# Pairwise three-way channel cross attention with output projection and normalisation

A Trainium2 kernel in raw Bass, and a series of changes to it. Each change is traced through the code, then its result is given.

The kernel takes 32 samples of two [128, 1024] inputs in 16 pairs and runs a three-stage software pipeline over them: `front` builds Gram matrices, `middle` turns them into attention and combined weights, and `back` applies the weights and normalises. SP loads and stores, PE transposes and multiplies, ACT copies PSUM to SBUF and makes high parts, DVE makes low parts and does softmax and statistics, and Pool makes the `xy_lo` parts and half of the attention blocks. Each engine runs its own copy of one schedule, through `steps` on every engine but SP, which writes it out with the last two full steps after its loop: two opening steps, a `Fori` loop holding two full steps, and two drain steps. Buffers are fixed SBUF and PSUM tensors, with four input and result slots. All cross-engine order, and the same-engine write-to-read order on DVE, comes from counted semaphores that are never reset.

## The inputs

The reference program's inputs, by name, type and shape:

~~~text
x: float32 [32, 128, 1024]
ctx_4096: float32 [32, 128, 1024]
L0_xattn_wq_rgb: float32 [128, 128]
L0_xattn_wk_rgb: float32 [128, 128]
L0_xattn_wv_rgb: float32 [128, 128]
L0_xattn_wq_point: float32 [128, 128]
L0_xattn_wk_point: float32 [128, 128]
L0_xattn_wv_point: float32 [128, 128]
L0_xattn_proj_r2p: float32 [128, 128]
L0_xattn_proj_p2r: float32 [128, 128]
L1_xattn_Wq: float32 [128, 128]
L1_xattn_bq: float32 [128]
L1_xattn_Wk: float32 [128, 128]
L1_xattn_bk: float32 [128]
L1_xattn_Wv: float32 [128, 128]
L1_xattn_bv: float32 [128]
L1_xattn_Wo: float32 [128, 128]
L1_xattn_bo: float32 [128]
L1_xattn_gn_w: float32 [128]
L1_xattn_gn_b: float32 [128]
~~~

## The kernel

This version passes the check below.

~~~python
import concourse.bass as bass
from concourse import mybir
from concourse.alu_op_type import AluOpType as ALU
from contextlib import ExitStack
B, C, N, H = 32, 128, 1024, 8
EPS = 1e-5
PAIRS = B // 2
CH = N // C
HC = CH // 2
HALF = N // 2
QUADS = 4
W32 = 32
PIECES = 4
NEG = -1e30
WNAMES = ["kpT", "qpT", "kT", "qrT", "krT", "qT", "vp", "vr", "oT", "ppT", "prT", "v", "bk_rows", "bq_rows"]
VNAMES = ["bq", "bo", "gn_w", "gn_b"]
def cross_attention_pair_kernel(nc, x, y, weights, vectors, quad_rows, consts, out):
    f32, f32r = mybir.dt.float32, mybir.dt.float32r
    ACT = mybir.ActivationFunctionType
    AX = mybir.AxisListType
    ctx = ExitStack()
    with ctx:
        def sb(name, shape, dt=f32):
            return ctx.enter_context(nc.sbuf_tensor(name, shape, dt))
        def pb(name, shape):
            return ctx.enter_context(nc.psum_tensor(name, shape, f32))
        def sem(name):
            return ctx.enter_context(nc.semaphore(name))
        wt = sb("wt", [C, len(WNAMES), C])
        vec = sb("vec", [C, len(VNAMES)])
        quad = sb("quad", [C, 2, W32])
        bk32, bv32 = quad[:, 0, :], quad[:, 1, :]
        cst = sb("cst", [C, 2 * C + W32 + 8])
        ident = cst[:, 0:C]
        mean_w = cst[:, C:2 * C]
        other_head = cst[:, 2 * C:2 * C + W32]
        k0 = 2 * C + W32
        zero_eps = cst[:, k0:k0 + 4]
        neg_half = cst[:, k0 + 4:k0 + 6]
        eps2 = cst[:, k0 + 6:k0 + 8]
        def w(name):
            return wt[:, WNAMES.index(name), :]
        def col(name):
            k = VNAMES.index(name)
            return vec[:, k:k + 1]
        nbq = sb("nbq", [C, 1])
        mask6 = sb("mask6", [C, 6, W32])
        raw = [sb(f"raw{n}", [C, 2, N]) for n in range(4)]
        y_blocks = [sb(f"y_blocks{n}", [C, QUADS, N // QUADS]) for n in range(4)]
        xy_hi = [sb(f"xy_hi{n}", [C, 2, N], f32r) for n in range(4)]
        xy_lo = [sb(f"xy_lo{n}", [C, 2, N], f32r) for n in range(4)]
        t_hi = [sb(f"t_hi{n}", [C, CH, 2 * C + 2], f32r) for n in range(2)]
        t_lo = [sb(f"t_lo{n}", [C, CH, 2 * C], f32r) for n in range(2)]
        gram = sb("gram", [C, 2, 2 * C + 2])
        u12 = sb("u12", [C, 2, 2, C])
        u3 = sb("u3", [C, 2, C])
        sk = sb("sk", [C, 2, C])
        sc_m = sb("sc_m", [C, 6, W32])
        sc_d = sb("sc_d", [C, 6, W32])
        probs = sb("probs", [C, 6, W32])
        smax = sb("smax", [C, 6])
        ssum = sb("ssum", [C, 6])
        sinv = sb("sinv", [C, 6])
        attn = sb("attn", [C, 6, C])
        abv_m = sb("abv_m", [C, 2, W32])
        abv_s = sb("abv_s", [C, 2])
        abv = sb("abv", [C, 2])
        z = sb("z", [C, 3, 2, C])
        nmat = sb("nmat", [C, 3, 2, C])
        cshift = [sb(f"cshift{n}", [C, 2]) for n in range(2)]
        pq_hi = [sb(f"pq_hi{n}", [C, 2, 2, C], f32r) for n in range(2)]
        pq_lo = [sb(f"pq_lo{n}", [C, 2, 2, C], f32r) for n in range(2)]
        gate = sb("gate", [1, 8])
        hstat = sb("hstat", [C, 2, 2, 6])
        pstat = sb("pstat", [C, 2, 2])
        mom = sb("mom", [C, 2, 2])
        gmom = sb("gmom", [C, 2, 2])
        musq = sb("musq", [C, 2])
        vraw = sb("vraw", [C, 2])
        var = sb("var", [C, 2])
        rstd = sb("rstd", [C, 2])
        cmu = sb("cmu", [C, 2])
        cms = sb("cms", [C, 2])
        nscale = sb("nscale", [C, 2])
        nbias = sb("nbias", [C, 2])
        res = [sb(f"res{n}", [C, N]) for n in range(4)]
        tpx = pb("tpx", [C, HC, C])
        tpy = pb("tpy", [C, HC, C])
        gacc = pb("gacc", [C, HALF])
        mid0 = pb("mid0", [C, HALF])
        mid1 = pb("mid1", [C, HALF])
        stat = pb("stat", [C, HALF])
        oacc = [pb(f"oacc{n}", [C, HALF]) for n in range(2)]
        consts_in = sem("consts_in")
        weights_in = sem("weights_in")
        x_in = [sem(f"x_in{n}") for n in range(4)]
        y_in = [sem(f"y_in{n}") for n in range(4)]
        blocks_in = [sem(f"blocks_in{n}") for n in range(4)]
        stored = [sem(f"stored{n}") for n in range(4)]
        prepared = sem("prepared")
        attn_zero = sem("attn_zero")
        ones_set = sem("ones_set")
        x_transposed = sem("x_transposed")
        y_transposed = sem("y_transposed")
        xhi_ready = sem("xhi_ready")
        yhi_ready = sem("yhi_ready")
        xlo_ready = sem("xlo_ready")
        ylo_ready = sem("ylo_ready")
        gram_done = sem("gram_done")
        gram_ready = sem("gram_ready")
        u12_done = sem("u12_done")
        u3_done = sem("u3_done")
        u12_ready = sem("u12_ready")
        u3_ready = sem("u3_ready")
        sk_ready = sem("sk_ready")
        scores_done = sem("scores_done")
        masked = sem("masked")
        max_ready = sem("max_ready")
        shifted = sem("shifted")
        exp_ready = sem("exp_ready")
        sum_ready = sem("sum_ready")
        inv_ready = sem("inv_ready")
        attn01_ready = sem("attn01_ready")
        attn23_ready = sem("attn23_ready")
        abv_step = sem("abv_step")
        abv_ready = sem("abv_ready")
        z_done = sem("z_done")
        z12_ready = sem("z12_ready")
        z3_ready = sem("z3_ready")
        m12_done = sem("m12_done")
        m3_done = sem("m3_done")
        wo_abv_done = sem("wo_abv_done")
        n_ready = sem("n_ready")
        c_ready = sem("c_ready")
        pq_done = sem("pq_done")
        pqhi_ready = sem("pqhi_ready")
        pqlo_ready = sem("pqlo_ready")
        split_hi = sem("split_hi")
        split_lo = sem("split_lo")
        o_done = sem("o_done")
        o_out = sem("o_out")
        hstat_ready = sem("hstat_ready")
        pstat_ready = sem("pstat_ready")
        mean_ready = sem("mean_ready")
        meansq_ready = sem("meansq_ready")
        mom_ready = sem("mom_ready")
        stat_done = sem("stat_done")
        gmom_ready = sem("gmom_ready")
        musq_ready = sem("musq_ready")
        vraw_ready = sem("vraw_ready")
        var_ready = sem("var_ready")
        rstd_ready = sem("rstd_ready")
        nscale_ready = sem("nscale_ready")
        cms_ready = sem("cms_ready")
        norm_ready = sem("norm_ready")
        normed = sem("normed")
        last_normed = sem("last_normed")
        def steps(eng, step):
            step(0, 0, True, False, False)
            step(0, 1, True, True, False)
            with eng.Fori(1, PAIRS // 2) as i:
                step(i, 0, True, True, True)
                step(i, 1, True, True, True)
            step(PAIRS // 2, 0, False, True, True)
            step(PAIRS // 2, 1, False, False, True)
        block = ctx.enter_context(nc.Block())
        @block.sync
        def _(sp):
            def load_x(h, n):
                sp.dma_start(raw[n][:, 0, :], x[4 * h + n]).then_inc(x_in[n], 16)
            def load_y_blocks(h, n):
                blocks = y[4 * h + n].rearrange("(i c) (a m) -> i a c m", c=W32, a=QUADS)
                for i in range(QUADS):
                    sp.dma_start(y_blocks[n][:, i, :], blocks[i]).then_inc(blocks_in[n], 16)
            def load_y(h, n):
                sp.dma_start(raw[n][:, 1, :], y[4 * h + n]).then_inc(y_in[n], 16)
            load_x(0, 0)
            sp.dma_start(cst[:, :], consts).then_inc(consts_in, 16)
            load_y_blocks(0, 0)
            load_x(0, 1)
            load_y_blocks(0, 1)
            load_y(0, 0)
            sp.dma_start(vec[:, :], vectors).then_inc(weights_in, 16)
            sp.dma_start(quad[:, :, :], quad_rows).then_inc(weights_in, 16)
            sp.dma_start(wt[:, :, :], weights).then_inc(weights_in, 16)
            load_x(0, 2)
            load_y_blocks(0, 2)
            load_y(0, 1)
            load_x(0, 3)
            load_y_blocks(0, 3)
            load_y(0, 2)
            load_y(0, 3)
            def step(h, u, front, middle, back, refill=True):
                for b in range(2):
                    n = 4 * h + 2 * u + b
                    if front and refill:
                        sp.wait_ge(split_hi, 2 * n + 2)
                        sp.wait_ge(split_lo, 2 * n + 2)
                        sp.wait_ge(x_transposed, 2 * n + 2)
                        sp.wait_ge(y_transposed, 2 * n + 2)
                        load_x(h + 1, 2 * u + b)
                        load_y_blocks(h + 1, 2 * u + b)
                        load_y(h + 1, 2 * u + b)
                for b in range(2):
                    q = 4 * h + 2 * u + b - 4
                    if back:
                        if middle or b == 0:
                            sp.wait_ge(normed, q + 3)
                        else:
                            sp.wait_ge(last_normed, 1)
                        sp.dma_start(out[q], res[2 * u + b][:, :]).then_inc(stored[2 * u + b], 16)
            step(0, 0, True, False, False)
            step(0, 1, True, True, False)
            with sp.Fori(1, PAIRS // 2 - 1) as i:
                step(i, 0, True, True, True)
                step(i, 1, True, True, True)
            last = PAIRS // 2 - 1
            step(last, 0, True, True, True, refill=False)
            step(last, 1, True, True, True, refill=False)
            step(last + 1, 0, False, True, True)
            step(last + 1, 1, False, False, True)
            for n in range(4):
                sp.wait_ge(stored[n], 16 * (B // 4 + 1))
        @block.tensor
        def _(pe):
            pe.wait_ge(consts_in, 16)
            pe.wait_ge(ones_set, 2)
            def x_transpose(h, u, b, i):
                slot = 2 * u + b
                t = 2 * (4 * h + slot) + i
                if i == 0:
                    pe.wait_ge(x_in[slot], 16 * (h + 1))
                if not (isinstance(t, int) and t < 1):
                    pe.wait_ge(xlo_ready, t)
                chunks = raw[slot][:, 0, :].rearrange("c (r m) -> c m r", m=CH)
                for c in range(HC):
                    mm = pe.transpose(tpx[:, c, :], chunks[:, HC * i + c], ident)
                mm.then_inc(x_transposed, 1)
            def gram_quarter(h, u, b, k):
                n = 4 * h + 2 * u + b
                pe.wait_ge(xlo_ready, 2 * n + k // 2 + 1)
                pe.wait_ge(ylo_ready, 2 * n + k // 2 + 1)
                if k == 0 and not (isinstance(n, int) and n < 1):
                    pe.wait_ge(gram_ready, n)
                for c in range(2 * k, 2 * k + 2):
                    yhi, ylo = t_hi[b][:, c, C:2 * C], t_lo[b][:, c, C:2 * C]
                    pe.matmul(gacc[:, 0:2 * C + 2], yhi, t_hi[b][:, c, :], start=(c == 0), stop=False)
                    pe.matmul(gacc[:, 0:2 * C], yhi, t_lo[b][:, c, :], start=False, stop=False,
                              skip_group_check=True)
                    mm = pe.matmul(gacc[:, 0:2 * C + 2], ylo, t_hi[b][:, c, :], start=False,
                                   stop=(c == CH - 1))
                if k == 3:
                    mm.then_inc(gram_done, 1)
            def out_half(h, u, b, half):
                slot = 2 * u + b
                n = 4 * h + slot
                if half == 0:
                    if b == 0:
                        pe.wait_ge(pqhi_ready, 2 * h + u + 1)
                    pe.wait_ge(split_hi, 2 * n + 2)
                    pe.wait_ge(split_lo, 2 * n + 2)
                pe.wait_ge(o_out, 2 * n + 1 + half)
                cols = slice(half * HALF, (half + 1) * HALF)
                for s in range(2):
                    whi = pq_hi[u][:, b, s, :]
                    pe.matmul(oacc[half][:, :], whi, xy_hi[slot][:, s, cols], start=(s == 0), stop=False)
                    pe.matmul(oacc[half][:, :], whi, xy_lo[slot][:, s, cols], start=False, stop=False)
                if half == 0 and b == 0:
                    pe.wait_ge(pqlo_ready, 2 * h + u + 1)
                for s in range(2):
                    mm = pe.matmul(oacc[half][:, :], pq_lo[u][:, b, s, :], xy_hi[slot][:, s, cols],
                                   start=False, stop=(s == 1))
                mm.then_inc(o_done, 1)
            def group_moments(p):
                pe.wait_ge(mom_ready, p + 1)
                pe.matmul(stat[:, 0:4], mean_w, mom[:, :, :], start=True, stop=True).then_inc(stat_done, 1)
            def u_products(p):
                if isinstance(p, int) and p == 0:
                    pe.wait_ge(weights_in, 48)
                    pe.wait_ge(prepared, 6)
                pe.wait_ge(gram_ready, 2 * p + 2)
                if not (isinstance(p, int) and p < 1):
                    pe.wait_ge(pqlo_ready, p)
                    pe.wait_ge(c_ready, p)
                for a in range(2):
                    mm = pe.matmul(mid0[:, a * 2 * C:(a + 1) * 2 * C], gram[:, a, 0:C], wt[:, 0:2, :],
                                   start=True, stop=True)
                mm.then_inc(u12_done, 1)
                for a in range(2):
                    mm = pe.matmul(mid1[:, a * C:(a + 1) * C], gram[:, a, C:2 * C], w("kT"), start=True, stop=True)
                mm.then_inc(u3_done, 1)
            def scores(p):
                pe.wait_ge(u12_ready, p + 1)
                pe.wait_ge(u3_ready, p + 1)
                for j in range(4):
                    q = slice(W32 * j, W32 * (j + 1))
                    s1 = mid0[q, 0:2 * W32]
                    pe.matmul(s1, w("qrT")[:, q], u12[:, :, 0, q], start=True, stop=True)
                for a in range(2):
                    for j in range(4):
                        q = slice(W32 * j, W32 * (j + 1))
                        s2 = mid0[q, (2 + a) * W32:(3 + a) * W32]
                        pe.matmul(s2, u12[:, a, 1, q], w("krT")[:, q], start=True, stop=True)
                for j in range(4):
                    q = slice(W32 * j, W32 * (j + 1))
                    s3 = mid0[q, 4 * W32:6 * W32]
                    pe.matmul(s3, w("qT")[:, q], u3[:, :, q], start=True, stop=False)
                pe.wait_ge(sk_ready, p + 1)
                for j in range(4):
                    q = slice(W32 * j, W32 * (j + 1))
                    s3 = mid0[q, 4 * W32:6 * W32]
                    mm = pe.matmul(s3, w("bq_rows")[:, q], sk[:, :, q], start=False, stop=True)
                mm.then_inc(scores_done, 1)
            def z_products(p):
                pe.wait_ge(attn01_ready, p + 1)
                pe.wait_ge(attn23_ready, p + 1)
                for i, name in enumerate(("vp", "vr", "oT")):
                    for a in range(2):
                        dst = mid1[:, (2 * i + a) * C:(2 * i + a + 1) * C] if i < 2 else mid0[:, a * C:(a + 1) * C]
                        mm = pe.matmul(dst, attn[:, 2 * i + a, :], w(name), start=True, stop=True)
                mm.then_inc(z_done, 1)
            def m_products(p):
                pe.wait_ge(z12_ready, p + 1)
                pe.matmul(mid1[:, 0:2 * C], w("ppT"), z[:, 0, :, :], start=True, stop=True)
                pe.matmul(mid1[:, 2 * C:4 * C], w("prT"), z[:, 1, :, :], start=True, stop=True).then_inc(m12_done, 1)
                pe.wait_ge(z3_ready, p + 1)
                pe.matmul(mid0[:, 0:2 * C], w("v"), z[:, 2, :, :], start=True, stop=True).then_inc(m3_done, 1)
                pe.wait_ge(abv_ready, p + 1)
                pe.matmul(mid0[:, 2 * C:2 * C + 2], w("oT"), abv[:, :], start=True, stop=True)\
                    .then_inc(wo_abv_done, 1)
            def pq_products(p):
                pe.wait_ge(n_ready, p + 1)
                for a in range(2):
                    for s in range(2):
                        k = 2 * a + s
                        mm = pe.matmul(mid1[:, k * C:(k + 1) * C], nmat[:, 1 - s, a, :], nmat[:, 2, a, :],
                                       start=True, stop=True)
                mm.then_inc(pq_done, 1)
            def step(h, u, front, middle, back):
                p = 2 * h + u
                if front:
                    x_transpose(h, u, 0, 0)
                if middle and not front:
                    u_products(p - 1)
                if back:
                    out_half(h - 1, u, 0, 0)
                if middle and front:
                    u_products(p - 1)
                if back:
                    out_half(h - 1, u, 0, 1)
                if front:
                    x_transpose(h, u, 0, 1)
                if middle:
                    scores(p - 1)
                if front:
                    gram_quarter(h, u, 0, 0)
                if back:
                    out_half(h - 1, u, 1, 0)
                if front:
                    x_transpose(h, u, 1, 0)
                if back:
                    out_half(h - 1, u, 1, 1)
                if front:
                    gram_quarter(h, u, 0, 1)
                    gram_quarter(h, u, 0, 2)
                if middle:
                    z_products(p - 1)
                if front:
                    x_transpose(h, u, 1, 1)
                    gram_quarter(h, u, 0, 3)
                if back:
                    group_moments(p - 2)
                if middle:
                    m_products(p - 1)
                if front:
                    gram_quarter(h, u, 1, 0)
                    gram_quarter(h, u, 1, 1)
                if middle:
                    pq_products(p - 1)
                if front:
                    gram_quarter(h, u, 1, 2)
                    gram_quarter(h, u, 1, 3)
            steps(pe, step)
        @block.scalar
        def _(act):
            def high_part(h, u, b, i, s):
                n = 4 * h + 2 * u + b
                act.wait_ge((x_transposed, y_transposed)[s], 2 * n + i + 1)
                if i == 0 and s == 0 and not (isinstance(n, int) and n < 2):
                    act.wait_ge(gram_done, n - 1)
                act.activation(t_hi[b][:, HC * i:HC * (i + 1), s * C:(s + 1) * C], (tpx, tpy)[s][:, :, :], ACT.Copy)\
                    .then_inc((xhi_ready, yhi_ready)[s], 1)
            def u12_out(p):
                act.wait_ge(u12_done, p + 1)
                act.activation(u12[:, :, :, :], mid0[:, :], ACT.Copy).then_inc(u12_ready, 1)
            def exponent(p):
                act.wait_ge(shifted, p + 1)
                act.activation(probs[:, :, :], sc_d[:, :, :], ACT.Exp).then_inc(exp_ready, 1)
            def z_out(p):
                act.wait_ge(z_done, p + 1)
                act.activation(z[:, 0:2, :, :], mid1[:, :], ACT.Copy).then_inc(z12_ready, 1)
                act.activation(z[:, 2, :, :], mid0[:, 0:2 * C], ACT.Copy).then_inc(z3_ready, 1)
            def pq_high(p, parity):
                act.wait_ge(pq_done, p + 1)
                act.activation(pq_hi[parity][:, :, :, :], mid1[:, :], ACT.Copy).then_inc(pqhi_ready, 1)
            def gram_out(p, b):
                n = 2 * p + b
                act.wait_ge(gram_done, n + 1)
                if b == 0 and not (isinstance(p, int) and p < 1):
                    act.wait_ge(u3_done, p)
                    act.wait_ge(u3_ready, p)
                    act.wait_ge(sk_ready, p)
                act.activation(gram[:, b, :], gacc[:, 0:2 * C + 2], ACT.Copy).then_inc(gram_ready, 1)
            def split_high(h, u, b, s, back):
                slot = 2 * u + b
                n = 4 * h + slot
                act.wait_ge((x_in, y_in)[s][slot], 16 * (h + 1))
                if s == 0 and back:
                    act.wait_ge(o_done, 2 * n - 6)
                act.activation(xy_hi[slot][:, s, :], raw[slot][:, s, :], ACT.Copy).then_inc(split_hi, 1)
            def out_to_sbuf(h, u, b, half):
                n = 4 * h + 2 * u + b
                act.wait_ge(o_done, 2 * n + half + 1)
                if half == 0:
                    act.wait_ge(stored[2 * u + b], 16 * (h + 1))
                act.activation(res[2 * u + b][:, half * HALF:(half + 1) * HALF], oacc[half][:, :], ACT.Copy)\
                    .then_inc(o_out, 1)
            def normalise(h, u, b):
                act.wait_ge(norm_ready, 2 * h + u + 1)
                act.activation(res[2 * u + b][:, :], res[2 * u + b][:, :], ACT.Identity,
                               bias=nbias[:, b:b + 1], scale=nscale[:, b:b + 1]).then_inc(normed, 1)
            def step(h, u, front, middle, back):
                p = 2 * h + u
                if front:
                    high_part(h, u, 0, 0, 0)
                    high_part(h, u, 0, 0, 1)
                if middle and not front:
                    u12_out(p - 1)
                if back:
                    out_to_sbuf(h - 1, u, 0, 0)
                if middle and front:
                    u12_out(p - 1)
                if back:
                    out_to_sbuf(h - 1, u, 0, 1)
                if front:
                    high_part(h, u, 0, 1, 0)
                if front and middle:
                    split_high(h, u, 0, 0, back)
                if front:
                    high_part(h, u, 0, 1, 1)
                if front and not middle:
                    split_high(h, u, 0, 0, back)
                if middle:
                    exponent(p - 1)
                if back:
                    out_to_sbuf(h - 1, u, 1, 0)
                if front and middle:
                    split_high(h, u, 0, 1, back)
                if front:
                    high_part(h, u, 1, 0, 0)
                if back:
                    out_to_sbuf(h - 1, u, 1, 1)
                if front:
                    high_part(h, u, 1, 0, 1)
                if front and middle:
                    split_high(h, u, 1, 0, back)
                if front and not middle:
                    split_high(h, u, 0, 1, back)
                if middle:
                    z_out(p - 1)
                if front:
                    high_part(h, u, 1, 1, 0)
                    gram_out(p, 0)
                    high_part(h, u, 1, 1, 1)
                if front and not middle:
                    split_high(h, u, 1, 0, back)
                if front:
                    split_high(h, u, 1, 1, back)
                if middle:
                    pq_high(p - 1, 1 - u)
                if back:
                    normalise(h - 1, u, 0)
                if front:
                    gram_out(p, 1)
                if back and (front or middle):
                    normalise(h - 1, u, 1)
            steps(act, step)
        @block.vector
        def _(dve):
            dve.memset(t_hi[0][:, :, 2 * C:].bitcast(f32), 1.0).then_inc(ones_set, 1)
            dve.memset(t_hi[1][:, :, 2 * C:].bitcast(f32), 1.0).then_inc(ones_set, 1)
            dve.memset(attn[:, :, :], 0.0).then_inc(attn_zero, 1)
            dve.memset(gate[:, 1:2], 0.0).then_inc(o_out, 2)
            dve.memset(gate[:, 2:3], 0.0).then_inc(normed, 2)
            for n in range(4):
                dve.memset(gate[:, 3 + n:4 + n], 0.0).then_inc(stored[n], 16)
            dve.wait_ge(attn_zero, 1)
            def prepare():
                dve.wait_ge(consts_in, 16)
                dve.wait_ge(weights_in, 48)
                s0, s1 = float(C // H) ** -0.5, float(C) ** -0.5
                dve.tensor_scalar(w("qpT"), w("qpT"), s0, None, ALU.mult).then_inc(prepared, 1)
                dve.tensor_scalar(w("qrT"), w("qrT"), s0, None, ALU.mult).then_inc(prepared, 1)
                dve.tensor_scalar(w("qT"), w("qT"), s1, None, ALU.mult).then_inc(prepared, 1)
                dve.tensor_scalar(w("bq_rows"), w("bq_rows"), s1, None, ALU.mult).then_inc(prepared, 1)
                dve.tensor_scalar(nbq[:, :], col("bq"), s1 * N, None, ALU.mult).then_inc(prepared, 1)
                dve.tensor_copy(mask6[:, 0:4, :], other_head.unsqueeze(1).broadcast_to([C, 4, W32]))
                dve.wait_ge(prepared, 5)
                for a in range(2):
                    last = dve.scalar_tensor_tensor(out=mask6[:, 4 + a, :], in0=bk32, scalar=nbq[:, :],
                                                    in1=other_head, op0=ALU.mult, op1=ALU.add)
                last.then_inc(prepared, 1)
                dve.wait_ge(prepared, 6)
            def y_transpose(h, u, b, i):
                slot = 2 * u + b
                t = 2 * (4 * h + slot) + i
                if i == 0:
                    dve.wait_ge(blocks_in[slot], 16 * QUADS * (h + 1))
                if not (isinstance(t, int) and t < 1):
                    dve.wait_ge(ylo_ready, t)
                blocks = y_blocks[slot][:, :, :].rearrange("p i (c m) -> p m i c", c=W32)
                dve.transpose(tpy[:, :, :].rearrange("p m (i c) -> p m i c", c=W32), blocks[:, HC * i:HC * (i + 1)])                    .then_inc(y_transposed, 1)
            def low_part(h, u, b, i, s):
                t = 2 * (4 * h + 2 * u + b) + i
                part = (slice(HC * i, HC * (i + 1)), slice(s * C, (s + 1) * C))
                dve.wait_ge((xhi_ready, yhi_ready)[s], t + 1)
                dve.tensor_tensor(t_lo[b][:, part[0], part[1]], (tpx, tpy)[s][:, :, :],
                                  t_hi[b][:, part[0], part[1]].bitcast(f32), ALU.subtract)\
                    .then_inc((xlo_ready, ylo_ready)[s], 1)
            def pq_low(p, parity):
                dve.wait_ge(pqhi_ready, p + 1)
                dve.tensor_tensor(pq_lo[parity][:, :, :, :].rearrange("p a s c -> p (a s c)"), mid1[:, :],
                                  pq_hi[parity][:, :, :, :].rearrange("p a s c -> p (a s c)").bitcast(f32),
                                  ALU.subtract).then_inc(pqlo_ready, 1)
            def half_stats(h, u, b, half):
                n = 4 * h + 2 * u + b
                dve.wait_ge(o_out, 2 * n + half + 3)
                dve.bn_stats(hstat[:, b, half, :], res[2 * u + b][:, half * HALF:(half + 1) * HALF])\
                    .then_inc(hstat_ready, 1)
            def partition_moments(p, u):
                dve.wait_ge(hstat_ready, 4 * p + 4)
                dve.memset(gate[:, 0:1], 0.0)
                for b in range(2):
                    dve.bn_aggr(pstat[:, b, :], hstat[:, b, :, :]).then_inc(pstat_ready, 1)
                dve.wait_ge(pstat_ready, 2 * p + 2)
                dve.wait_ge(c_ready, p + 1)
                dve.tensor_tensor(mom[:, 0, :], pstat[:, :, 0], cshift[u][:, :], ALU.add).then_inc(mean_ready, 1)
                dve.wait_ge(mean_ready, p + 1)
                dve.tensor_tensor(musq[:, :], mom[:, 0, :], mom[:, 0, :], ALU.mult).then_inc(meansq_ready, 1)
                dve.wait_ge(meansq_ready, p + 1)
                dve.tensor_tensor(mom[:, 1, :], musq[:, :], pstat[:, :, 1], ALU.add).then_inc(mom_ready, 1)
            def variance(p, u):
                dve.wait_ge(stat_done, p + 1)
                dve.tensor_tensor(gmom[:, :, :], stat[:, 0:4].rearrange("p (m b) -> p m b", b=2),
                                  zero_eps.rearrange("p (m b) -> p m b", b=2), ALU.add).then_inc(gmom_ready, 1)
                dve.wait_ge(gmom_ready, p + 1)
                dve.tensor_tensor(musq[:, :], gmom[:, 0, :], gmom[:, 0, :], ALU.mult).then_inc(musq_ready, 1)
                dve.tensor_tensor(cmu[:, :], cshift[u][:, :], gmom[:, 0, :], ALU.subtract)
                dve.wait_ge(musq_ready, p + 1)
                dve.tensor_tensor(vraw[:, :], gmom[:, 1, :], musq[:, :], ALU.subtract).then_inc(vraw_ready, 1)
                dve.wait_ge(vraw_ready, p + 1)
                dve.tensor_tensor(var[:, :], vraw[:, :], eps2, ALU.max).then_inc(var_ready, 1)
            def norm_scale(p):
                dve.wait_ge(rstd_ready, p + 1)
                dve.wait_ge(normed, 2 * p + 2)
                dve.tensor_scalar(nscale[:, :], rstd[:, :], col("gn_w"), None, ALU.mult).then_inc(nscale_ready, 1)
                dve.wait_ge(nscale_ready, p + 1)
                dve.tensor_tensor(cms[:, :], cmu[:, :], nscale[:, :], ALU.mult).then_inc(cms_ready, 1)
                dve.wait_ge(cms_ready, p + 1)
                dve.tensor_scalar(nbias[:, :], cms[:, :], col("gn_b"), None, ALU.add).then_inc(norm_ready, 1)
            def keys_times_sums(p):
                if not (isinstance(p, int) and p < 1):
                    dve.wait_ge(scores_done, p)
                dve.wait_ge(gram_ready, 2 * p + 2)
                for a in range(2):
                    last = dve.tensor_scalar(sk[:, a, :], w("kT"), gram[:, a, 2 * C:2 * C + 1], None, ALU.mult)
                last.then_inc(sk_ready, 1)
            def normalise(h, u, b):
                dve.wait_ge(norm_ready, 2 * h + u + 1)
                dve.tensor_scalar(res[2 * u + b][:, :], res[2 * u + b][:, :], nscale[:, b:b + 1], nbias[:, b:b + 1],
                                  ALU.mult, ALU.add).then_inc(last_normed, 1)
            def u3_out(p):
                dve.wait_ge(u3_done, p + 1)
                for a in range(2):
                    last = dve.scalar_tensor_tensor(out=u3[:, a, :], in0=w("bk_rows"),
                                                    scalar=gram[:, a, 2 * C:2 * C + 1],
                                                    in1=mid1[:, a * C:(a + 1) * C], op0=ALU.mult, op1=ALU.add)
                last.then_inc(u3_ready, 1)
            def shift_scores(p):
                dve.wait_ge(scores_done, p + 1)
                dve.tensor_tensor(sc_m[:, :, :], mid0[:, 0:6 * W32].rearrange("p (i c) -> p i c", c=W32),
                                  mask6[:, :, :], ALU.add).then_inc(masked, 1)
                dve.wait_ge(masked, p + 1)
                dve.tensor_reduce(smax[:, :], sc_m[:, :, :], AX.X, ALU.max).then_inc(max_ready, 1)
                dve.wait_ge(max_ready, p + 1)
                dve.tensor_tensor(sc_d[:, :, :], sc_m[:, :, :],
                                  smax[:, :].unsqueeze(2).broadcast_to([C, 6, W32]), ALU.subtract)\
                    .then_inc(shifted, 1)
            def softmax_out(p):
                dve.wait_ge(exp_ready, p + 1)
                dve.tensor_reduce(ssum[:, :], probs[:, :, :], AX.X, ALU.add).then_inc(sum_ready, 1)
                dve.tensor_tensor(abv_m[:, :, :], probs[:, 4:6, :], bv32.unsqueeze(1).broadcast_to([C, 2, W32]),
                                  ALU.mult).then_inc(abv_step, 1)
                dve.wait_ge(sum_ready, p + 1)
                dve.reciprocal(sinv[:, :], ssum[:, :]).then_inc(inv_ready, 1)
                dve.wait_ge(abv_step, 2 * p + 1)
                dve.tensor_reduce(abv_s[:, :], abv_m[:, :, :], AX.X, ALU.add).then_inc(abv_step, 1)
                dve.wait_ge(inv_ready, p + 1)
                for j in range(2):
                    q = slice(W32 * j, W32 * (j + 1))
                    last = dve.tensor_tensor(attn[q, :, q], probs[q, :, :],
                                             sinv[q, :].unsqueeze(2).broadcast_to([W32, 6, W32]), ALU.mult)
                last.then_inc(attn01_ready, 1)
                dve.wait_ge(abv_step, 2 * p + 2)
                dve.tensor_tensor(abv[:, :], abv_s[:, :], sinv[:, 4:6], ALU.mult).then_inc(abv_ready, 1)
            def n_out(p):
                dve.wait_ge(m12_done, p + 1)
                dve.tensor_tensor(nmat[:, 0:2, :, :].rearrange("p i a c -> p (i a) c"),
                                  mid1[:, :].rearrange("p (i c) -> p i c", c=C),
                                  ident.unsqueeze(1).broadcast_to([C, 4, C]), ALU.add)
                dve.wait_ge(m3_done, p + 1)
                dve.wait_ge(wo_abv_done, p + 1)
                dve.tensor_tensor(nmat[:, 2, :, :], mid0[:, 0:2 * C].rearrange("p (i c) -> p i c", c=C),
                                  ident.unsqueeze(1).broadcast_to([C, 2, C]), ALU.add).then_inc(n_ready, 1)
            def c_out(p, parity):
                dve.wait_ge(wo_abv_done, p + 1)
                dve.tensor_scalar(cshift[parity][:, :], mid0[:, 2 * C:2 * C + 2], col("bo"), None, ALU.add)\
                    .then_inc(c_ready, 1)
            def step(h, u, front, middle, back):
                p = 2 * h + u
                if front:
                    y_transpose(h, u, 0, 0)
                    low_part(h, u, 0, 0, 0)
                    low_part(h, u, 0, 0, 1)
                if back:
                    half_stats(h - 1, u, 0, 0)
                if middle:
                    keys_times_sums(p - 1)
                    u3_out(p - 1)
                if front:
                    y_transpose(h, u, 0, 1)
                if back:
                    half_stats(h - 1, u, 0, 1)
                if front:
                    low_part(h, u, 0, 1, 0)
                if middle:
                    shift_scores(p - 1)
                if front:
                    low_part(h, u, 0, 1, 1)
                if middle:
                    softmax_out(p - 1)
                if front:
                    y_transpose(h, u, 1, 0)
                if back:
                    half_stats(h - 1, u, 1, 0)
                    half_stats(h - 1, u, 1, 1)
                if front:
                    low_part(h, u, 1, 0, 0)
                if back:
                    partition_moments(p - 2, u)
                if front:
                    low_part(h, u, 1, 0, 1)
                    y_transpose(h, u, 1, 1)
                if back:
                    variance(p - 2, u)
                if middle:
                    n_out(p - 1)
                if front:
                    low_part(h, u, 1, 1, 0)
                    low_part(h, u, 1, 1, 1)
                if middle:
                    c_out(p - 1, 1 - u)
                if back:
                    norm_scale(p - 2)
                if back and not front and not middle:
                    normalise(h - 1, u, 1)
                if front and not middle:
                    prepare()
                if middle:
                    pq_low(p - 1, 1 - u)
            steps(dve, step)
        @block.gpsimd
        def _(pool):
            pool.wait_ge(consts_in, 16)
            def softmax_out(p, split):
                pool.wait_ge(split_lo, split)
                if isinstance(p, int) and p == 0:
                    pool.wait_ge(attn_zero, 1)
                else:
                    pool.wait_ge(z_done, p)
                pool.wait_ge(inv_ready, p + 1)
                for j in range(2, 4):
                    q = slice(W32 * j, W32 * (j + 1))
                    last = pool.tensor_tensor(attn[q, :, q], probs[q, :, :],
                                              sinv[q, :].unsqueeze(2).broadcast_to([W32, 6, W32]), ALU.mult)
                last.then_inc(attn23_ready, 1)
                pool.wait_ge(attn23_ready, p + 1)
            def split_low(h, u, b, s):
                slot = 2 * u + b
                pool.wait_ge(split_hi, 2 * (4 * h + slot) + s + 1)
                for c in range(PIECES):
                    cols = slice(c * N // PIECES, (c + 1) * N // PIECES)
                    piece = pool.tensor_tensor(xy_lo[slot][:, s, cols], raw[slot][:, s, cols],
                                               xy_hi[slot][:, s, cols].bitcast(f32), ALU.subtract)
                piece.then_inc(split_lo, 1)
            def step(h, u, front, middle, back):
                p = 2 * h + u
                if middle:
                    softmax_out(p - 1, 2 * (4 * h + 2 * u) if front else 2 * B)
                if front:
                    split_low(h, u, 0, 0)
                    split_low(h, u, 0, 1)
                if back:
                    pool.wait_ge(var_ready, p - 1)
                    pool.tensor_tensor(rstd[:, :], var[:, :], neg_half, ALU.pow).then_inc(rstd_ready, 1)
                if front:
                    split_low(h, u, 1, 0)
                    split_low(h, u, 1, 1)
            steps(pool, step)
def kernel(**inputs):
    import numpy as np
    import concourse.bacc as _bacc
    from concourse import mybir as _mybir
    from concourse.bass_utils import run_bass_kernel_spmd as _run
    a = {k: np.asarray(v) for k, v in inputs.items()}
    l0 = lambda k: a["L0_xattn_" + k]
    l1 = lambda k: a["L1_xattn_" + k]
    rows = lambda v: np.broadcast_to(v[None, :], (C, C))
    mats = {"kpT": l0("wk_point").T, "qpT": l0("wq_point").T, "kT": l1("Wk").T, "qrT": l0("wq_rgb").T,
            "krT": l0("wk_rgb").T, "qT": l1("Wq").T, "vp": l0("wv_point"), "vr": l0("wv_rgb"),
            "oT": l1("Wo").T, "ppT": l0("proj_p2r").T, "prT": l0("proj_r2p").T, "v": l1("Wv"),
            "bk_rows": rows(l1("bk")), "bq_rows": rows(l1("bq"))}
    weights = np.ascontiguousarray(np.stack([mats[k] for k in WNAMES], axis=1))
    vectors = np.ascontiguousarray(np.stack([l1(k) for k in VNAMES], axis=1))
    quad_rows = np.ascontiguousarray(np.stack(
        [np.repeat(l1(k).reshape(QUADS, W32), W32, axis=0) for k in ("bk", "bv")], axis=1))
    ch = np.arange(C)
    w32 = np.arange(W32)
    consts = np.concatenate([
        np.eye(C), np.full((C, C), 1.0 / C),
        np.where((ch[:, None] % W32) // (C // H) == w32[None, :] // (C // H), 0.0, NEG),
        np.zeros((C, 2)), np.full((C, 2), EPS), np.full((C, 2), -0.5), np.full((C, 2), EPS)], axis=1).astype(np.float32)
    nc = _bacc.Bacc("TRN2", target_bir_lowering=False, num_devices=1)
    arrays = {"x": np.ascontiguousarray(a["x"]), "ctx": np.ascontiguousarray(a["ctx_4096"]), "weights": weights,
              "vectors": vectors, "quad_rows": quad_rows, "consts": consts}
    args = [nc.dram_tensor(f"in_{k}", v.shape, _mybir.dt.from_np(v.dtype), kind="ExternalInput").ap()
            for k, v in arrays.items()]
    out = nc.dram_tensor("out", (B, C, N), _mybir.dt.float32, kind="ExternalOutput").ap()
    cross_attention_pair_kernel(nc, *args, out)
    r = _run(nc, [{f"in_{k}": v for k, v in arrays.items()}], core_ids=[0])
    return r.results[0]["out"]
~~~

## The check

Each version is built for the chip and then run in the instruction-level simulator with its race detector on. The run must end, and the outputs must be finite and agree with the reference within bounds. A version can fail by a data race (a PSUM bank conflict among them), a semaphore race, a deadlock, NaN or inf, wrong values, a read of memory that it has not written, or a refusal by the build. The simulator fills memory that was never written with NaN and refuses most reads of bytes that still belong to an earlier tile.

## Change 1, to the kernel above

~~~diff
--- before.py
+++ after.py
@@ -11,6 +11,7 @@
 QUADS = 4
 W32 = 32
 PIECES = 4
+WARM = 2
 NEG = -1e30
 WNAMES = ["kpT", "qpT", "kT", "qrT", "krT", "qT", "vp", "vr", "oT", "ppT", "prT", "v", "bk_rows", "bq_rows"]
 VNAMES = ["bq", "bo", "gn_w", "gn_b"]
@@ -166,30 +167,21 @@
         block = ctx.enter_context(nc.Block())
         @block.sync
         def _(sp):
-            def load_x(h, n):
+            def load(h, u, b):
+                n = 2 * u + b
                 sp.dma_start(raw[n][:, 0, :], x[4 * h + n]).then_inc(x_in[n], 16)
-            def load_y_blocks(h, n):
                 blocks = y[4 * h + n].rearrange("(i c) (a m) -> i a c m", c=W32, a=QUADS)
                 for i in range(QUADS):
                     sp.dma_start(y_blocks[n][:, i, :], blocks[i]).then_inc(blocks_in[n], 16)
-            def load_y(h, n):
                 sp.dma_start(raw[n][:, 1, :], y[4 * h + n]).then_inc(y_in[n], 16)
-            load_x(0, 0)
             sp.dma_start(cst[:, :], consts).then_inc(consts_in, 16)
-            load_y_blocks(0, 0)
-            load_x(0, 1)
-            load_y_blocks(0, 1)
-            load_y(0, 0)
+            load(0, 0, 0)
+            load(0, 0, 1)
+            sp.dma_start(wt[:, :, :], weights).then_inc(weights_in, 16)
             sp.dma_start(vec[:, :], vectors).then_inc(weights_in, 16)
             sp.dma_start(quad[:, :, :], quad_rows).then_inc(weights_in, 16)
-            sp.dma_start(wt[:, :, :], weights).then_inc(weights_in, 16)
-            load_x(0, 2)
-            load_y_blocks(0, 2)
-            load_y(0, 1)
-            load_x(0, 3)
-            load_y_blocks(0, 3)
-            load_y(0, 2)
-            load_y(0, 3)
+            load(0, 1, 0)
+            load(0, 1, 1)
             def step(h, u, front, middle, back, refill=True):
                 for b in range(2):
                     n = 4 * h + 2 * u + b
@@ -198,9 +190,7 @@
                         sp.wait_ge(split_lo, 2 * n + 2)
                         sp.wait_ge(x_transposed, 2 * n + 2)
                         sp.wait_ge(y_transposed, 2 * n + 2)
-                        load_x(h + 1, 2 * u + b)
-                        load_y_blocks(h + 1, 2 * u + b)
-                        load_y(h + 1, 2 * u + b)
+                        load(h + 1, u, b)
                 for b in range(2):
                     q = 4 * h + 2 * u + b - 4
                     if back:
@@ -223,6 +213,11 @@
                 sp.wait_ge(stored[n], 16 * (B // 4 + 1))
         @block.tensor
         def _(pe):
+            def warm_up():
+                for k in range(WARM):
+                    pe.matmul(oacc[0][:, 0:3 * C], attn[:, 0, :], attn[:, 1:4, :], start=True, stop=True)
+            pe.wait_ge(attn_zero, 1)
+            warm_up()
             pe.wait_ge(consts_in, 16)
             pe.wait_ge(ones_set, 2)
             def x_transpose(h, u, b, i):
@@ -340,11 +335,11 @@
                 p = 2 * h + u
                 if front:
                     x_transpose(h, u, 0, 0)
-                if middle and not front:
-                    u_products(p - 1)
+                if front and not middle:
+                    warm_up()
                 if back:
                     out_half(h - 1, u, 0, 0)
-                if middle and front:
+                if middle:
                     u_products(p - 1)
                 if back:
                     out_half(h - 1, u, 0, 1)
@@ -440,6 +435,8 @@
                     out_to_sbuf(h - 1, u, 0, 0)
                 if middle and front:
                     u12_out(p - 1)
+                if middle and front and not back:
+                    split_high(h, 0, 1, 1, False)
                 if back:
                     out_to_sbuf(h - 1, u, 0, 1)
                 if front:
@@ -472,10 +469,10 @@
                     high_part(h, u, 1, 1, 0)
                     gram_out(p, 0)
                     high_part(h, u, 1, 1, 1)
+                if front and middle:
+                    split_high(h, u, 1, 1, back)
                 if front and not middle:
                     split_high(h, u, 1, 0, back)
-                if front:
-                    split_high(h, u, 1, 1, back)
                 if middle:
                     pq_high(p - 1, 1 - u)
                 if back:
@@ -487,9 +484,9 @@
             steps(act, step)
         @block.vector
         def _(dve):
+            dve.memset(attn[:, :, :], 0.0).then_inc(attn_zero, 1)
             dve.memset(t_hi[0][:, :, 2 * C:].bitcast(f32), 1.0).then_inc(ones_set, 1)
             dve.memset(t_hi[1][:, :, 2 * C:].bitcast(f32), 1.0).then_inc(ones_set, 1)
-            dve.memset(attn[:, :, :], 0.0).then_inc(attn_zero, 1)
             dve.memset(gate[:, 1:2], 0.0).then_inc(o_out, 2)
             dve.memset(gate[:, 2:3], 0.0).then_inc(normed, 2)
             for n in range(4):
@@ -630,13 +627,15 @@
                 p = 2 * h + u
                 if front:
                     y_transpose(h, u, 0, 0)
+                if middle:
+                    keys_times_sums(p - 1)
+                if front:
                     low_part(h, u, 0, 0, 0)
                     low_part(h, u, 0, 0, 1)
+                if middle:
+                    u3_out(p - 1)
                 if back:
                     half_stats(h - 1, u, 0, 0)
-                if middle:
-                    keys_times_sums(p - 1)
-                    u3_out(p - 1)
                 if front:
                     y_transpose(h, u, 0, 1)
                 if back:
@@ -653,10 +652,10 @@
                     y_transpose(h, u, 1, 0)
                 if back:
                     half_stats(h - 1, u, 1, 0)
+                if front:
+                    low_part(h, u, 1, 0, 0)
+                if back:
                     half_stats(h - 1, u, 1, 1)
-                if front:
-                    low_part(h, u, 1, 0, 0)
-                if back:
                     partition_moments(p - 2, u)
                 if front:
                     low_part(h, u, 1, 0, 1)
@@ -668,14 +667,14 @@
                 if front:
                     low_part(h, u, 1, 1, 0)
                     low_part(h, u, 1, 1, 1)
+                if front and not middle:
+                    prepare()
                 if middle:
                     c_out(p - 1, 1 - u)
                 if back:
                     norm_scale(p - 2)
                 if back and not front and not middle:
                     normalise(h - 1, u, 1)
-                if front and not middle:
-                    prepare()
                 if middle:
                     pq_low(p - 1, 1 - u)
             steps(dve, step)
~~~

This change regroups the input loads, adds PE warm-up matmuls, moves one first-step split_high into the second step, and reorders several PE, ACT and DVE calls. Two things are to be checked: whether every split_hi count awaited by split_low and the refill stands for the intended xy_hi half, and whether warm_up's accesses to attn and oacc[0] are ordered against softmax_out and out_half.

`split_low` waits for `2 * (4 * h + slot) + s + 1`. In step (0, 0) ACT calls `split_high` for (b, s) = (0, 0), (0, 1), (1, 0): counts 1 to 3. In step (0, 1), the only one with `middle and front and not back`, `split_high(h, 0, 1, 1, False)` fills `xy_hi[1][:, 1, :]` as count 4, before slot 2 begins at 5. Later steps add four in slot order. ACT's queue is strict FIFO (the Trainium skill, "PSUM — Partial Sum Buffer"), so each count names its half, and the refill's `2 * n + 2` covers both. Count 4 follows `u12_out(0)`, which needs `prepared` 6 and `gram_ready` 2; neither depends on Pool.

The first `warm_up` follows `pe.wait_ge(attn_zero, 1)`, and both calls precede `scores(0)` on PE, whose matmuls complete in program order by the same page. DVE and Pool overwrite `attn` only after `exp_ready` and `inv_ready` reach 1, both behind `scores_done` 1. `warm_up` leaves `o_done` alone, and `out_half` restarts `oacc[0]` with `start=(s == 0)` before ACT reads it.

The regrouped loads issue the same transfers, so load counts are unchanged. In step (8, 0) `out_half(7, 0, 0, 0)` now runs before `u_products(15)`, but all its waits are met by earlier steps, so ACT's `u12_out(15)` still gets its count.

Verdict: it passes the check.

Result: the version passed the check.

## Change 2, to the kernel above

~~~diff
--- before.py
+++ after.py
@@ -434,22 +434,16 @@
                 if front:
                     high_part(h, u, 0, 0, 0)
                     high_part(h, u, 0, 0, 1)
-                if middle and not front:
+                if back:
+                    out_to_sbuf(h - 1, u, 0, 0)
+                if middle:
                     u12_out(p - 1)
                 if back:
-                    out_to_sbuf(h - 1, u, 0, 0)
-                if middle and front:
-                    u12_out(p - 1)
-                if back:
                     out_to_sbuf(h - 1, u, 0, 1)
                 if front:
                     high_part(h, u, 0, 1, 0)
-                if front and middle:
                     split_high(h, u, 0, 0, back)
-                if front:
                     high_part(h, u, 0, 1, 1)
-                if front and not middle:
-                    split_high(h, u, 0, 0, back)
                 if middle:
                     exponent(p - 1)
                 if back:
~~~

This change makes ACT run out_to_sbuf(h - 1, u, 0, 0) before u12_out in every step, and places split_high(h, u, 0, 0, back) between the two high_part calls in every front step. Two things are to be checked: whether PE can finish out_half(h - 1, u, 0, 0) before u12_out runs in the drain step, and whether split_hi increments keep the order split_low counts on.

The drain step is step (8, 0), with `middle` and `back`. PE there runs `u_products(15)`, then `out_half(7, 0, 0, 0)` with n = 28. ACT now waits first for `o_done` 57, then for `u12_done` 16. PE's `u_products(15)` needs `gram_ready` 32, `pqlo_ready` 15 and `c_ready` 15. `out_half` needs `pqhi_ready` 15, `split_hi` 58, `split_lo` 58, `o_out` 57 and `pqlo_ready` 15. All of these come from earlier steps; none needs `u12_ready` 16. PE first waits for that in `scores(15)`, later. ACT's other wait, `stored[0]` at 128, is the initial 16 plus seven stores. ACT therefore passes both waits. In the full steps the order is unchanged.

`split_high(h, u, 0, 0, back)` moves only in step (0, 0), ahead of `high_part(h, u, 0, 1, 1)`. It waits for `x_in[0]` 16 alone. The calls still run (0, 0), (0, 1), (1, 0), (1, 1), giving counts 1 to 4. ACT is strict FIFO (the Trainium skill, "PSUM — Partial Sum Buffer"), so `split_low`'s thresholds still name the intended halves.

Verdict: it passes the check.

Result: the version passed the check.

## Change 3, on top of change 2

~~~diff
--- before.py
+++ after.py
@@ -11,6 +11,7 @@
 QUADS = 4
 W32 = 32
 PIECES = 4
+WARM = 2
 NEG = -1e30
 WNAMES = ["kpT", "qpT", "kT", "qrT", "krT", "qT", "vp", "vr", "oT", "ppT", "prT", "v", "bk_rows", "bq_rows"]
 VNAMES = ["bq", "bo", "gn_w", "gn_b"]
@@ -223,6 +224,11 @@
                 sp.wait_ge(stored[n], 16 * (B // 4 + 1))
         @block.tensor
         def _(pe):
+            def warm_up():
+                for k in range(WARM):
+                    pe.matmul(oacc[0][:, 0:3 * C], attn[:, 0, :], attn[:, 1:4, :], start=True, stop=True)
+            pe.wait_ge(attn_zero, 1)
+            warm_up()
             pe.wait_ge(consts_in, 16)
             pe.wait_ge(ones_set, 2)
             def x_transpose(h, u, b, i):
@@ -262,14 +268,10 @@
                 pe.wait_ge(o_out, 2 * n + 1 + half)
                 cols = slice(half * HALF, (half + 1) * HALF)
                 for s in range(2):
-                    whi = pq_hi[u][:, b, s, :]
+                    whi, wlo = pq_hi[u][:, b, s, :], pq_lo[u][:, b, s, :]
                     pe.matmul(oacc[half][:, :], whi, xy_hi[slot][:, s, cols], start=(s == 0), stop=False)
                     pe.matmul(oacc[half][:, :], whi, xy_lo[slot][:, s, cols], start=False, stop=False)
-                if half == 0 and b == 0:
-                    pe.wait_ge(pqlo_ready, 2 * h + u + 1)
-                for s in range(2):
-                    mm = pe.matmul(oacc[half][:, :], pq_lo[u][:, b, s, :], xy_hi[slot][:, s, cols],
-                                   start=False, stop=(s == 1))
+                    mm = pe.matmul(oacc[half][:, :], wlo, xy_hi[slot][:, s, cols], start=False, stop=(s == 1))
                 mm.then_inc(o_done, 1)
             def group_moments(p):
                 pe.wait_ge(mom_ready, p + 1)
@@ -340,11 +342,9 @@
                 p = 2 * h + u
                 if front:
                     x_transpose(h, u, 0, 0)
-                if middle and not front:
-                    u_products(p - 1)
                 if back:
                     out_half(h - 1, u, 0, 0)
-                if middle and front:
+                if middle:
                     u_products(p - 1)
                 if back:
                     out_half(h - 1, u, 0, 1)
@@ -442,8 +442,12 @@
                     out_to_sbuf(h - 1, u, 0, 1)
                 if front:
                     high_part(h, u, 0, 1, 0)
+                if front and middle:
                     split_high(h, u, 0, 0, back)
+                if front:
                     high_part(h, u, 0, 1, 1)
+                if front and not middle:
+                    split_high(h, u, 0, 0, back)
                 if middle:
                     exponent(p - 1)
                 if back:
@@ -466,10 +470,10 @@
                     high_part(h, u, 1, 1, 0)
                     gram_out(p, 0)
                     high_part(h, u, 1, 1, 1)
+                if front and middle:
+                    split_high(h, u, 1, 1, back)
                 if front and not middle:
                     split_high(h, u, 1, 0, back)
-                if front:
-                    split_high(h, u, 1, 1, back)
                 if middle:
                     pq_high(p - 1, 1 - u)
                 if back:
@@ -481,9 +485,9 @@
             steps(act, step)
         @block.vector
         def _(dve):
+            dve.memset(attn[:, :, :], 0.0).then_inc(attn_zero, 1)
             dve.memset(t_hi[0][:, :, 2 * C:].bitcast(f32), 1.0).then_inc(ones_set, 1)
             dve.memset(t_hi[1][:, :, 2 * C:].bitcast(f32), 1.0).then_inc(ones_set, 1)
-            dve.memset(attn[:, :, :], 0.0).then_inc(attn_zero, 1)
             dve.memset(gate[:, 1:2], 0.0).then_inc(o_out, 2)
             dve.memset(gate[:, 2:3], 0.0).then_inc(normed, 2)
             for n in range(4):
@@ -624,13 +628,15 @@
                 p = 2 * h + u
                 if front:
                     y_transpose(h, u, 0, 0)
+                if middle:
+                    keys_times_sums(p - 1)
+                if front:
                     low_part(h, u, 0, 0, 0)
                     low_part(h, u, 0, 0, 1)
+                if middle:
+                    u3_out(p - 1)
                 if back:
                     half_stats(h - 1, u, 0, 0)
-                if middle:
-                    keys_times_sums(p - 1)
-                    u3_out(p - 1)
                 if front:
                     y_transpose(h, u, 0, 1)
                 if back:
@@ -647,10 +653,10 @@
                     y_transpose(h, u, 1, 0)
                 if back:
                     half_stats(h - 1, u, 1, 0)
+                if front:
+                    low_part(h, u, 1, 0, 0)
+                if back:
                     half_stats(h - 1, u, 1, 1)
-                if front:
-                    low_part(h, u, 1, 0, 0)
-                if back:
                     partition_moments(p - 2, u)
                 if front:
                     low_part(h, u, 1, 0, 1)
@@ -662,14 +668,14 @@
                 if front:
                     low_part(h, u, 1, 1, 0)
                     low_part(h, u, 1, 1, 1)
+                if front and not middle:
+                    prepare()
                 if middle:
                     c_out(p - 1, 1 - u)
                 if back:
                     norm_scale(p - 2)
                 if back and not front and not middle:
                     normalise(h - 1, u, 1)
-                if front and not middle:
-                    prepare()
                 if middle:
                     pq_low(p - 1, 1 - u)
             steps(dve, step)
~~~

This change adds a PE warm-up, merges out_half's matmul loops without the pqlo_ready wait, puts conditions on two split_high calls, and reorders PE and DVE work. Two things are to be checked: whether every pq_lo read in out_half is ordered after the pq_low that wrote it, and whether split_high fills every xy_hi half and brings split_hi to every awaited count.

`out_half` keeps `pe.wait_ge(pqhi_ready, 2 * h + u + 1)` and now reads `wlo` with no other wait on the weights. DVE's `pq_low` begins only after that same `pqhi_ready` count, so the wait says nothing about `pq_lo`. The next `pqlo_ready` wait on PE, in `u_products`, now follows `out_half(h - 1, u, 0, 0)` in every step that runs both. That read is unordered, first in step (1, 0).

In step (0, 0) ACT now calls `split_high` for (0, 0), (0, 1) and (1, 0) only; the (1, 1) call requires `middle`. `split_hi` stands at 3 and nothing has written `xy_hi[1][:, 1, :]`. In step (0, 1), `split_high(h, u, 0, 0, back)` fills `xy_hi[2][:, 0, :]` and raises the count to 4. Pool's `split_low(0, 0, 1, 1)` waits for exactly 4, passes, and reads the unwritten half of `xy_hi[1]`.

This comes before the `pq_lo` fault: `pqhi_ready` 1 depends on `attn23_ready` 1, which Pool raises only after `split_lo` 4, hence after this read. The sixteen front steps also give 63 increments where the final `out_half` awaits 64.

Verdict: it reads memory that it has not written, or goes out of bounds.

Result: the version read memory that it had not written, or went out of bounds.

~~~text
RuntimeError: Attempt to read data for sbuf tensor xy_hi1 (id: 21) accessed memory that's uninitialized
~~~

## Change 4, to the kernel above

~~~diff
--- before.py
+++ after.py
@@ -11,6 +11,7 @@
 QUADS = 4
 W32 = 32
 PIECES = 4
+WARM = 2
 NEG = -1e30
 WNAMES = ["kpT", "qpT", "kT", "qrT", "krT", "qT", "vp", "vr", "oT", "ppT", "prT", "v", "bk_rows", "bq_rows"]
 VNAMES = ["bq", "bo", "gn_w", "gn_b"]
@@ -223,6 +224,11 @@
                 sp.wait_ge(stored[n], 16 * (B // 4 + 1))
         @block.tensor
         def _(pe):
+            def warm_up():
+                for k in range(WARM):
+                    pe.matmul(oacc[0][:, 0:3 * C], attn[:, 0, :], attn[:, 1:4, :], start=True, stop=True)
+            pe.wait_ge(attn_zero, 1)
+            warm_up()
             pe.wait_ge(consts_in, 16)
             pe.wait_ge(ones_set, 2)
             def x_transpose(h, u, b, i):
@@ -340,11 +346,11 @@
                 p = 2 * h + u
                 if front:
                     x_transpose(h, u, 0, 0)
-                if middle and not front:
-                    u_products(p - 1)
+                if front and not middle:
+                    warm_up()
                 if back:
                     out_half(h - 1, u, 0, 0)
-                if middle and front:
+                if middle:
                     u_products(p - 1)
                 if back:
                     out_half(h - 1, u, 0, 1)
@@ -440,6 +446,8 @@
                     out_to_sbuf(h - 1, u, 0, 0)
                 if middle and front:
                     u12_out(p - 1)
+                if middle and front and not back:
+                    split_high(h, 0, 1, 1, False)
                 if back:
                     out_to_sbuf(h - 1, u, 0, 1)
                 if front:
@@ -472,10 +480,10 @@
                     high_part(h, u, 1, 1, 0)
                     gram_out(p, 0)
                     high_part(h, u, 1, 1, 1)
+                if front and middle:
+                    split_high(h, u, 1, 1, back)
                 if front and not middle:
                     split_high(h, u, 1, 0, back)
-                if front:
-                    split_high(h, u, 1, 1, back)
                 if middle:
                     pq_high(p - 1, 1 - u)
                 if back:
@@ -487,9 +495,9 @@
             steps(act, step)
         @block.vector
         def _(dve):
+            dve.memset(attn[:, :, :], 0.0).then_inc(attn_zero, 1)
             dve.memset(t_hi[0][:, :, 2 * C:].bitcast(f32), 1.0).then_inc(ones_set, 1)
             dve.memset(t_hi[1][:, :, 2 * C:].bitcast(f32), 1.0).then_inc(ones_set, 1)
-            dve.memset(attn[:, :, :], 0.0).then_inc(attn_zero, 1)
             dve.memset(gate[:, 1:2], 0.0).then_inc(o_out, 2)
             dve.memset(gate[:, 2:3], 0.0).then_inc(normed, 2)
             for n in range(4):
@@ -630,13 +638,15 @@
                 p = 2 * h + u
                 if front:
                     y_transpose(h, u, 0, 0)
+                if middle:
+                    keys_times_sums(p - 1)
+                if front:
                     low_part(h, u, 0, 0, 0)
                     low_part(h, u, 0, 0, 1)
+                if middle:
+                    u3_out(p - 1)
                 if back:
                     half_stats(h - 1, u, 0, 0)
-                if middle:
-                    keys_times_sums(p - 1)
-                    u3_out(p - 1)
                 if front:
                     y_transpose(h, u, 0, 1)
                 if back:
@@ -653,10 +663,10 @@
                     y_transpose(h, u, 1, 0)
                 if back:
                     half_stats(h - 1, u, 1, 0)
+                if front:
+                    low_part(h, u, 1, 0, 0)
+                if back:
                     half_stats(h - 1, u, 1, 1)
-                if front:
-                    low_part(h, u, 1, 0, 0)
-                if back:
                     partition_moments(p - 2, u)
                 if front:
                     low_part(h, u, 1, 0, 1)
@@ -668,12 +678,12 @@
                 if front:
                     low_part(h, u, 1, 1, 0)
                     low_part(h, u, 1, 1, 1)
+                if front and not middle:
+                    prepare()
                 if middle:
                     c_out(p - 1, 1 - u)
                 if back:
                     norm_scale(p - 2)
-                if back and not front and not middle:
-                    normalise(h - 1, u, 1)
                 if front and not middle:
                     prepare()
                 if middle:
@@ -682,8 +692,17 @@
         @block.gpsimd
         def _(pool):
             pool.wait_ge(consts_in, 16)
+            pool.wait_ge(weights_in, 48)
+            def keys_times_sums(p):
+                if not (isinstance(p, int) and p < 1):
+                    pool.wait_ge(scores_done, p)
+                pool.wait_ge(gram_ready, 2 * p + 2)
+                pool.tensor_tensor(sk[:, :, :], w("kT").unsqueeze(1).broadcast_to([C, 2, C]),
+                                   gram[:, :, 2 * C:2 * C + 1].broadcast_to([C, 2, C]), ALU.mult)\
+                    .then_inc(sk_ready, 1)
             def softmax_out(p, split):
                 pool.wait_ge(split_lo, split)
+                pool.wait_ge(sk_ready, p + 1)
                 if isinstance(p, int) and p == 0:
                     pool.wait_ge(attn_zero, 1)
                 else:
@@ -705,6 +724,8 @@
                 piece.then_inc(split_lo, 1)
             def step(h, u, front, middle, back):
                 p = 2 * h + u
+                if middle:
+                    keys_times_sums(p - 1)
                 if middle:
                     softmax_out(p - 1, 2 * (4 * h + 2 * u) if front else 2 * B)
                 if front:
~~~

This change adds a PE warm-up, a Pool keys_times_sums and an earlier prepare call, removes the DVE step's normalise call, and reorders PE, ACT and DVE work. Two things are to be checked: whether prepare and keys_times_sums each execute exactly once per result and semaphore count they produce, and whether the last store's wait on last_normed is met after res[3] is normalised.

Step (0, 0) on DVE now holds two `prepare()` calls under `front and not middle`. The first raises `prepared` from 0 to 6. The second writes `nbq` again, as increment 11, and then executes `dve.wait_ge(prepared, 5)`. The count is already at least 6, so the wait passes without covering this write. The `scalar_tensor_tensor` behind it reads `nbq[:, :]` as its scalar with no semaphore after the new write: a data race.

On a chip this one read would be harmless. The Trainium skill's "VectorE: DVE Perf Modes" states that one intervening Vector op removes the stale read; the `mask6` copy intervenes, and both calls store the same value. The second call also scales `qpT`, `qrT`, `qT` and `bq_rows` a second time.

`keys_times_sums` runs on both DVE and Pool, so `sk` has two writers and `sk_ready` gains two per pair. DVE's call comes in step (0, 1), after both `prepare()` calls. `last_normed` has no increment left and `res[3]` no final normalise, so SP's wait on `last_normed` would block, but only in step (8, 1).

Verdict: it fails with a data race.

Result: the version failed with a data race.

~~~text
RaceCondition: Single-core race (core 0)
READ(nbq) without proper synchronization with prior op WRITE(nbq) which is DVE instruction #34, but this READ is only synchronized with DVE instructions through #29.
Prior Instruction I-1506 : DVE TensorScalarPtr out=[dt.float32@nbq_set:[[1, 128], [1, 1]]] in=[dt.float32@vec_set:[[4, 128], [1, 1]], 90.50966799187809] op0=AluOpType.mult reverse0=False op1=AluOpType.bypass reverse1=False apply_transpose=False is_tensor_scalar_addr=False is_scalar_tensor_tensor=False is_tensor_tensor_scan=False negate_second_output=False  update:S[prepared]++1
[cut]
~~~
